# A change to a kernel

A Trainium2 kernel in raw Bass. Each change is traced through the code before it is run; then its result is given, and at the end why.

## The inputs

From the reference program:

~~~python
kernel_name = 'mk_metaformer_d1_conv_nhwc256_r4_10b186'
~~~

The reference program's inputs, by name, type and shape:

~~~text
x: float32 [32, 16, 16, 64]
L0_conv_w_q: float32 [1, 1, 64, 256]
L0_conv_w_k: float32 [1, 1, 64, 256]
L0_conv_w_v: float32 [1, 1, 64, 256]
L0_conv_w_local: float32 [3, 3, 256, 256]
L0_conv_b_local: float32 [256]
L0_conv_w_out: float32 [1, 1, 256, 64]
L0_conv_b_out: float32 [64]
L0_ffn_Wg: float32 [64, 8]
L0_ffn_bg: float32 [8]
L0_ffn_W1: float32 [8, 64, 256]
L0_ffn_b1: float32 [8, 256]
L0_ffn_W2: float32 [8, 256, 64]
L0_ffn_b2: float32 [8, 64]
~~~

## The kernel

This version passes the check below. Parts that the changes do not touch are left out, as marked.

~~~python
import itertools
import numpy as np
import concourse.bass as bass
from concourse import mybir
from contextlib import ExitStack
F32 = mybir.dt.float32
F16 = mybir.dt.float16
U32 = mybir.dt.uint32
ACT = mybir.ActivationFunctionType
ALU = mybir.AluOpType
AX = mybir.AxisListType
B, HI, WI, C = 32, 16, 16, 64
HEADS, DK, WSZ = 8, 32, 8
HC = HEADS * DK
E, HID = 8, 256
P = 128
WT = WSZ * WSZ
NT = B * HI * WI // P
TG = 4
NG = NT // TG
GT = TG * P
IG = GT // (HI * WI)
PAIRS = HEADS // 2
TAPS = 9
PADW = WI + 4
PADH = HI + 2
KH = HID // P
BT = 2 * TG
CLS = E * (E - 1) // 2
CAP = NT * P
DYN = NT - 1
BLOCKS = CLS + DYN
NOROW = NT * P
ROW = 2 * C + 4
# ... lines 35 to 37 left out
REC = R_B2 + C // 2
SLOTS = 22
REACH = 6
LANES = 16
GANG = 4
EPS_C, EPS_T = 1e-6, 1e-5
SCALE = DK ** -0.5
XS = 16.0
WS = 16.0
def at(g, per, extra):
    return g * per + extra
def sh(g, d):
    return g + d
def real(g):
    return 0 <= g < NG
def is_step(g, s):
    return g == s
def tile(g, u):
    return sh(g, u // TG), u % TG
def idx(g, per, extra=0):
    return at(g, per, extra)
def wait(eng, sem, value):
    if value > 0:
        eng.wait_ge(sem, value)
def steps(body, first, last):
    for s in range(first, last + 1):
        body(s)
TP = (TAPS + 1) // 2
QT = NT // 4
LOADS = (0, QT // 2, QT, 2 * QT, 3 * QT, NT)
LAST = NG + 3
BATCH = [(2 * b, 2) for b in range(NG // 2)]
NB = len(BATCH)
LATE = NG // 2 - 3
SHARED = NG // 2 - 2
def stats_slot(b):
    return 4 * (BATCH[b][0] + BATCH[b][1] + 1) + 2
STEADY = dict(norm=(1, 2, 3), halves=(4, 5, 6, 7), low=(6, 8), turned=9, xs=10, gate=11, gate_out=11, logits=11, top=(12, 12),
              index=(13, 13), classes=(13, 14), tanh=15, ranks=15, ranks_out=15, weights=16, place=17,
              send=(18, 19, 20, 21, 22, 23, 24, 25))
PLANS = {b: STEADY for b in range(3)}
# ... lines 79 to 87 left out
def parts(b, step, g, u):
    slots = PLANS[b].get(step, ())
    return [k for k, slot in enumerate(slots if isinstance(slots, tuple) else (slots,)) if stats_slot(b) + slot == 4 * g + u]
def due(step, g, u):
    return [(b, k) for b in range(NB) for k in parts(b, step, g, u)]
EARLY = 5
FIRST = TG * (BATCH[EARLY][0] + BATCH[EARLY][1]) - CLS
REST = DYN - FIRST
HEAD = 7
TABLE = FIRST + 5
def full_of(j):
    if j < FIRST:
        return j
    return j - CLS if j >= FIRST + CLS else None
def block_of(d):
    return d if d < FIRST else d + CLS
PAIR_OF = list(itertools.combinations(range(E), 2))
def groups(b):
    return range(BATCH[b][0], BATCH[b][0] + BATCH[b][1])
def tiles_of(b):
    return range(TG * BATCH[b][0], TG * (BATCH[b][0] + BATCH[b][1]))
def program(nc, x, w_qk, w_vh, w_v, w_local, b_local, w_out, b_out, wg, bg, w1, b2, w2b1, cst, cst16, rows_hbm, out):
    ctx = ExitStack()
    with ctx:
        def sb(name, shape, dt=F32):
            return ctx.enter_context(nc.sbuf_tensor(name, shape, dt))
        def sem(name):
            return ctx.enter_context(nc.semaphore(name))
        ident = sb("ident", [P, P])
        ident16 = sb("ident16", [P, P], F16)
        sel16 = sb("sel16", [P, 2, P], F16)
        both16 = sb("both16", [P, 2, C], F16)
        cst_sb = sb("cst_sb", [P, 6, CLS])
        seq16 = sb("seq16", [P, 2, P], F16)
        ones32 = sb("ones32", [P, CLS])
        wqkT = sb("wqkT", [DK, HEADS, 3, C])
        wvTh = sb("wvTh", [DK, HEADS, C])
        wvT = sb("wvT", [P, 2, C])
        wloc = sb("wloc", [P, 2, TAPS, HC])
        wo_sb = sb("wo_sb", [P, 2, C])
        wo_h = sb("wo_h", [DK, HEADS, C])
        vl = sb("vl", [P, TP, HC])
        vlT = sb("vlT", [P, TP, 2, P])
        rows = sb("rows", [3, P])
        cols = sb("cols", [P, 3])
# ... lines 133 to 141 left out
        x_sb = sb("x_sb", [P, NT, C])
        rowb = sb("rowb", [P, NT, ROW])
        st = sb("st", [P, NT, 6])
        mean = sb("mean", [P, NT])
        rstd = sb("rstd", [P, NT])
        va = sb("va", [P, NT])
        vb = sb("vb", [P, NT])
        vc = sb("vc", [P, NT])
        xn = sb("xn", [P, 2, TG, C])
        xc = sb("xc", [P, 2, TG, C])
        hl = sb("hl", [P, 2, TG, 2, C], F16)
        xsp = sb("xsp", [P, 3, IG, PADH, PADW], F16)
        bd = sb("bd", [P, 2, TG * 2, 2, WT])
        bt = sb("bt", [P, 2, TG * 2, P])
        aa = sb("aa", [P, 2, PAIRS, GT])
        sc = sb("sc", [P, 2, HEADS, WT])
        pe_ = sb("pe_", [P, 2, HEADS, WT])
        pn = sb("pn", [P, 2, HEADS * WT])
        pt = sb("pt", [P, 2, PAIRS, P])
        mx = sb("mx", [P, 2, HEADS])
        sm = sb("sm", [P, 2, HEADS])
        rs = sb("rs", [P, 2, HEADS])
        zs = sb("zs", [P, 2, TG, PAIRS, P])
        ys = sb("ys", [P, 2, GT])
        cv32 = ys[:].rearrange("p b t -> p (b t)")[0:C, 0:TAPS * C]
        tmp = sb("tmp", [P, 2, TG, C])
# ... lines 168 to 196 left out
        zrow = sb("zrow", [P, ROW])
        lastu = sb("lastu", [1, CLS], U32)
        wl = wloc[:].rearrange("p k t o -> p (k t o)")
        w1s = wl[:, 0:E * HID].rearrange("p (e n) -> p e n", e=E)
        b2s = wl[:, E * HID:E * (HID + C)].rearrange("p (e c) -> p e c", e=E)
        rec16 = wrec[:].bitcast(F16)
        row16 = rowb[:].bitcast(F16)
        x1 = rowb[:, :, C:2 * C]
        def records(flat, first, count):
            return [flat[:, first + k * 2 * REC:first + (k + 1) * 2 * REC].rearrange("p (x r) -> p x r", x=2) for k in range(count)]
        zf = zs[:].rearrange("p b t a c -> p (b t a c)")
        xq = bd[:, :, :, 0]
        xw = bt[:, :, :, 0:C]
        xr = zf[:, 0:SLOTS * ROW].rearrange("p (s r) -> p s r", s=SLOTS)
        xt0 = SLOTS * ROW
        xtt = zf[:, xt0:xt0 + 3 * C].bitcast(F16).rearrange("p (s n) -> p s n", s=3)
        ob = bt[:].rearrange("p b t j -> p (b t j)")[:, 0:LANES * C].rearrange("p (s c) -> p s c", s=LANES)
        af = aa[:].rearrange("p b a t -> p (b a t)")
        hh = af[:, 0:2 * 4 * P].rearrange("p (s q n) -> p s q n", s=2, q=4)
        wcur = (records(x_sb[:].rearrange("p t c -> p (t c)"), 0, 4) + records(wl, 0, 5) + records(af, 2 * 4 * P, 3)
                + records(bd[:].rearrange("p b t k j -> p (b t k j)"), 0, 2)
                + [records(t[:].rearrange("p b h j -> p (b h j)"), 0, 1)[0] for t in (sc, pe_, pt)]
                + records(pn[:].rearrange("p b n -> p (b n)"), 0, 1)
                + records(rowb[:].rearrange("p t r -> p (t r)"), 0, 10))
        RING = len(wcur)
        SENT_FROM = RING - 10
        banks = [ctx.enter_context(nc.psum_tensor(f"bank{i}", [P, 512], F32)) for i in range(8)]
# ... lines 224 to 232 left out
        ident_ready = sem("ident_ready")
# ... lines 234 to 236 left out
        wvo_done = sem("wvo_done")
        wvo_ready = sem("wvo_ready")
# ... lines 239 to 260 left out
        xt_done = sem("xt_done")
        xsp_ready = sem("xsp_ready")
        bd_ready = sem("bd_ready")
# ... lines 264 to 266 left out
        dots_done = sem("dots_done")
# ... lines 268 to 281 left out
        x1_ready = sem("x1_ready")
# ... lines 283 to 331 left out
        XSWAP, X16, XT, A0, A1, YT, A2, A3 = range(8)
        turn = [banks[5 + (k + 1) % 3] for k in range(8)]
        a_turn = (A0, A1, A2, A3)
        def rt_bank(b):
            return turn[XT] if b < LATE else turn[XSWAP]
        def gate_words(b):
            return rt_bank(b)[:, 0:TG * BATCH[b][1] * 2 * E]
        def rank_words(b):
            return turn[X16][:, 2 * P:2 * P + (TG * BATCH[b][1] + 1) * CLS]
# ... lines 341 to 345 left out
        def half(bank):
            return bank[:, 0:256].bitcast(F16)
        def weights_of(j):
            if full_of(j) is None:
                lo, hi = PAIR_OF[j - FIRST]
                return wrec[:, lo:hi + 1:hi - lo]
            return wcur[full_of(j) % RING]
        def values_of(eng, words, most):
            _, values = nc.values_load_multi_w_load_instructions(
                words, engines=[eng.engine], min_val=0, max_val=most,
                skip_runtime_bounds_check_because="the table is written on the chip from counts that lie in this range")
            return values
        @block.sync
        def _(sp):
            def load_x(k):
                tiles = slice(LOADS[k], LOADS[k + 1])
                sp.dma_start(x_sb[:, tiles, :], x_tiles[:, tiles, :]).then_inc(x_in[k], 16)
            load_x(0)
            sp.dma_start(wvTh[:], w_vh).then_inc(wv_in, 16)
# ... lines 365 to 384 left out
            for j in range(BLOCKS):
# ... lines 386 to 402 left out
                start = starts[(d if d is not None and d < FIRST else k if d is None else d - FIRST) % GANG]
                sp.dma_start(xr[:, j % SLOTS], rows_hbm[bass.ds(start, P), :]).then_inc(row_in[j % SLOTS], 16)
        @block.gpsimd
        def _(pool):
            nc.gpsimd.memset(ident[:], 0.0).then_inc(pool_step, 1)
            nc.gpsimd.memset(ones32[:], 1.0).then_inc(ident_ready, 1)
            pool.wait_ge(pool_step, 1)
            nc.gpsimd.affine_select(out=ident[:], in_=ident[:], compare_op=ALU.not_equal, fill=1.0, base=0,
                                    pattern=[[-1, P]], channel_multiplier=1).then_inc(ident_ready, 1)
            pool.wait_ge(ident_ready, 2)
            nc.gpsimd.tensor_copy(ident16[:], ident[:]).then_inc(ident_ready, 1)
            for w in range(2):
                pool.wait_ge(ident_ready, 3 + w)
                nc.gpsimd.tensor_copy(sel16[:, w].rearrange("p (k a c) -> p k a c", k=2, c=WSZ),
                                      ident16[:].rearrange("p (a n c) -> p a n c", n=2, c=WSZ)[:, :, w].unsqueeze(1)
                                      .broadcast_to([P, 2, WSZ, WSZ])).then_inc(ident_ready, 1)
            for k in range(2):
                rows_k = slice(k * C, (k + 1) * C)
                pool.wait_ge(ident_ready, 5 + k)
                nc.gpsimd.tensor_copy(both16[rows_k], ident16[rows_k, rows_k].unsqueeze(1).broadcast_to([C, 2, C])).then_inc(ident_ready, 1)
            pool.wait_ge(ident_ready, 7)
            nc.gpsimd.memset(xsp[:], 0.0).then_inc(zeroed, 1)
            nc.gpsimd.memset(half_pow[:], -0.5).then_inc(rows_set, 1)
            nc.gpsimd.memset(zrow[:, 0:2 * C + 2], 0.0).then_inc(rows_set, 1)
            nc.gpsimd.iota(zrow[:, 2 * C + 2:ROW].bitcast(U32), [[0, 2]], base=NOROW, channel_multiplier=0).then_inc(rows_set, 1)
            nc.gpsimd.iota(rowb[:, :, 2 * C + 2:ROW].bitcast(U32), [[P, NT], [0, 2]], base=0, channel_multiplier=1).then_inc(rows_set, 1)
            def before_normalise(g, u):
                if u == 1:
                    wait(pool, norm_ready, at(g, 1, 0))
                    if is_step(g, 2):
                        pool.wait_ge(rstd_ready, 2)
                    if is_step(g, 4):
                        pool.wait_ge(rstd_ready, 3)
                if u == 2:
                    wait(pool, half_ready, at(g, 2, 1))
                    wait(pool, x16_done, at(g, 1, -1))
                    wait(pool, xswap_done, at(g, 1, -1))
            def normalise(g, u):
                b = g % 2
                def of_tile(a):
                    return a[:, bass.ds(idx(g, TG), TG)].unsqueeze(2).broadcast_to([P, TG, C])
                if u == 1:
                    nc.gpsimd.tensor_tensor(xc[:, b], x_sb[:, bass.ds(idx(g, TG), TG), :], of_tile(mean), ALU.subtract).then_inc(half_ready, 1)
                if u == 2:
                    nc.gpsimd.tensor_tensor(xn[:, b], xc[:, b], of_tile(rstd), ALU.mult).then_inc(xn_ready, 1)
                    nc.gpsimd.tensor_tensor(hl[:, b, :, 0, :], xc[:, b], of_tile(rstd), ALU.mult).then_inc(half_ready, 1)
                if u == 3:
                    wait(pool, xn_ready, at(g, 1, 0))
                    wait(pool, half_ready, at(g, 2, 2))
                    nc.gpsimd.tensor_tensor(hl[:, b, :, 1, :], xn[:, b], hl[:, b, :, 0, :], ALU.subtract).then_inc(norm_ready, 1)
            pool_n = [0]
            def link(ins):
                pool_n[0] += 1
                ins.then_inc(ln2_step, 1)
            def linked():
                pool.wait_ge(ln2_step, pool_n[0])
            def token_norm(b, part):
                n = TG * BATCH[b][1]
# ... lines 461 to 463 left out
                if part == 0:
                    wait(pool, stats2_ready, groups(b)[-1] + 1)
                    if b == 0:
                        pool.wait_ge(rows_set, 4)
                    link(nc.gpsimd.tensor_tensor(a, me, mo, ALU.subtract))
                    link(nc.gpsimd.tensor_tensor(v, qe, qo, ALU.add))
# ... lines 470 to 491 left out
            def power(b):
                n = TG * BATCH[b][1]
                pool.wait_ge(power_in, b - SHARED + 1)
                nc.gpsimd.tensor_tensor(vs[:, 3, 0:n], vs[:, 2, 0:n], half_pow[:, 0:n], ALU.pow).then_inc(power_out, 1)
            def low_half(g):
                tiles = slice(g * TG, (g + 1) * TG)
                wait(pool, high2_ready, g + 1)
                nc.gpsimd.tensor_tensor(row16[:, tiles, C:2 * C], xn2[:, g % 2], row16[:, tiles, 0:C],
                                        ALU.subtract).then_inc(norm2_ready, 1)
            def send(b, k):
                t = tiles_of(b)[k]
                if k == 0:
                    wait(pool, pos_ready, b + 1)
                    wait(pool, weights_ready, b + 1)
                    wait(pool, norm2_ready, groups(b)[-1] + 1)
                    if b == 0:
                        pool.wait_ge(filled, 16)
                nc.gpsimd.indirect_dma_start(out=rows_hbm, out_offset=bass.IndirectOffsetOnAxis(ap=posu[:, t:t + 1], axis=0),
                                             in_=rowb[:, t], in_offset=None, bounds_check=CLS * CAP - 1,
                                             oob_is_err=False).then_inc(sent[int(b > EARLY)], 16)
            def body(g):
                nn = sh(g, 2)
                for u in range(TG):
# ... lines 515 to 525 left out
                    if real(t):
                        if real(nn):
                            before_normalise(nn, u)
                            normalise(nn, u)
                        wait(pool, rs_ready, at(t, TG, v + 1))
                        wait(pool, pt_done, at(t, TG, v - 1))
                        nc.gpsimd.tensor_tensor(pn[:, v % 2, :].rearrange("p (h j) -> p h j", h=HEADS), pe_[:, v % 2],
                                                rs[:, v % 2].unsqueeze(2).broadcast_to([P, HEADS, WT]), ALU.mult).then_inc(pn_ready, 1)
# ... lines 534 to 548 left out
            for k in range(LANES):
                pool.wait_ge(stored[k], 16 * len(range(k, BLOCKS, LANES)))
        @block.scalar
        def _(act):
# ... lines 553 to 580 left out
            def second_xs(b):
                n = TG * BATCH[b][1]
                wait(act, xt2_done, b + 1)
                wait(act, gate_done, b)
                nc.scalar.copy(xs2[:, 0:n * P], rt_bank(b)[:].bitcast(F16)[:, 0:n * P]).then_inc(xs2_ready, 1)
            def gate_out(b):
                n = TG * BATCH[b][1]
                wait(act, gate_done, b + 1)
                wait(act, lg_ready, b - 1)
                nc.scalar.copy(gx[:, b % 2, 0:n], gate_words(b).rearrange("p (t k e) -> p t k e", t=n, k=2)).then_inc(gate_out_ready, 1)
            def gate_tanh(b):
                n = TG * BATCH[b][1]
                wait(act, gap_ready, b + 1)
                wait(act, weights_ready, b)
                nc.scalar.activation(th[:, 0:n], gs[:, 2, 0:n], ACT.Tanh, scale=0.5).then_inc(tanh_ready, 1)
            def ranks_out(b):
                n = TG * BATCH[b][1]
                wait(act, rank_done, b + 1)
                wait(act, pos_ready, b)
                nc.scalar.copy(rk[:, 0:n + 1], rank_words(b).rearrange("p (t k) -> p t k", k=CLS)).then_inc(rank_ready, 1)
            def conv_weights_out(u):
                if u == 0:
                    for j in range(2):
                        act.wait_ge(vl_done, j + 1)
                        nc.scalar.copy(vl[:, 2 * j:2 * j + 2], vlb[j][:].rearrange("p (m o) -> p m o", m=2)).then_inc(vl_ready, 1)
                if u == 1:
                    act.wait_ge(vl_done, 3)
                    nc.scalar.copy(vl[0:C, TP - 1], vlb[2][0:C, 0:HC]).then_inc(vl_ready, 1)
                for j in range(2):
                    if u == j + 1:
                        act.wait_ge(vlT_done, j + 1)
                        nc.scalar.copy(vlT[:, 2 * j:2 * j + 2], vltb[j][:].rearrange("p (m a c) -> p m a c", m=2, a=2)).then_inc(vlT_ready, 1)
                if u == 2:
                    act.wait_ge(vlT_done, 3)
                    nc.scalar.copy(vlT[:, TP - 1, :, 0:C], vltb[2][:, 0:2 * C].rearrange("p (a c) -> p a c", a=2)).then_inc(vlT_ready, 1)
                if u == 3:
                    act.wait_ge(cw_done, 1)
# ... lines 618 to 620 left out
            def keys_out(nxt, pr):
                wait(act, a_done, at(nxt, PAIRS, pr + 1))
                wait(act, dots_done, at(nxt, TG, -TG))
                dst = aa[:, nxt % 2, pr, :].rearrange("p (n ty c) -> p ty n c", n=2, c=WSZ)
                nc.scalar.mul(dst, turn[a_turn[pr]][:].rearrange("p (ty n c) -> p ty n c", n=2, c=WSZ), 1.0 / WS).then_inc(a_ready, 1)
            def values_out(g, u):
                t, v = tile(g, u - 4)
                if real(t):
                    wait(act, z_done, at(t, TG, v + 1))
                    wait(act, att_done, at(t, 1, -1))
                    nc.scalar.copy(zs[:, t % 2, v], zb[:].rearrange("p (a b) -> p a b", a=PAIRS)).then_inc(z_ready, 1)
            def body(g):
                nxt = sh(g, 1)
                for u in range(TG):
# ... lines 635 to 644 left out
                    if u == 1 and real(nxt):
# ... lines 646 to 649 left out
                        src = half(turn[X16])
                        nc.scalar.copy(xsp[:, nxt % 3, :, 1:1 + HI, 2:2 + WI],
                                       src.rearrange("p (m y c) -> p m y c", m=IG, y=HI)).then_inc(xsp_ready, 1)
                    t, v = tile(g, u - 3)
                    if real(t):
                        wait(act, pt_done, at(t, TG, v + 1))
                        wait(act, z_done, at(t, TG, v - 1))
                        nc.scalar.copy(pt[:, v % 2], ptb[:].rearrange("p (a b) -> p a b", a=PAIRS)).then_inc(pt_ready, 1)
                    if u == 1 and real(nxt):
                        for b, k in due("ranks_out", g, u):
                            ranks_out(b)
                    if u == 2 and real(nxt):
                        keys_out(nxt, 0)
                        keys_out(nxt, 1)
                    t, v = tile(g, u)
                    if real(t):
                        wait(act, sub_ready, at(t, TG, v + 1))
                        wait(act, pn_ready, at(t, TG, v - 1))
                        wait(act, sum_ready, at(t, TG, v - 1))
                        nc.scalar.activation(pe_[:, v % 2], sc[:, v % 2], ACT.Exp,
                                             scale=SCALE / XS / XS).then_inc(exp_ready, 1)
                    if is_step(g, 0):
                        conv_weights_out(u)
                    if is_step(g, -1) and u == 3:
                        act.wait_ge(sq_in, 2)
# ... lines 675 to 678 left out
                    if is_step(g, 3):
# ... lines 680 to 682 left out
                        if u == 3:
                            nc.scalar.copy(rec16[:, :, 2 * R_B2:2 * REC], b2s).then_inc(w1_high, 1)
                    prv = sh(g, -2)
                    if u == 0 and real(prv):
                        wait(act, att_done, at(prv, 1, 1))
                        wait(act, yt_done, at(prv, 1, -1))
                        nc.scalar.activation(ys[:, prv % 2, :], attb[:], ACT.Identity, scale=1.0 / (XS * WS), bias=ybias[:, 0:1]).then_inc(y_ready, 1)
                    if u == 1 and real(g):
                        wait(act, z_done, at(g, TG, -TG))
                        wait(act, xswap_done, at(g, 1, 1))
                        src = turn[XSWAP][:].rearrange("p (n t c) -> p t n c", n=2, t=TG)
                        nc.scalar.copy(xw[:, g % 2].rearrange("p (t n) c -> p t n c", n=2), src).then_inc(xw_ready, 1)
                    for b, k in due("xs", g, u):
                        if b > 4:
# ... lines 697 to 708 left out
            def rows_t(j):
                wait(act, xt3_done, j + 1)
                wait(act, hid_done, 2 * (j - 2))
                nc.scalar.copy(xtt[:, j % 3], half(xtb[j % 2])[:, 0:P]).then_inc(xt3_ready, 1)
            nc.scalar.activation(ybias[:], ybias[:], ACT.Gelu)
            rows_t(0)
# ... lines 715 to 725 left out
        def _(dve):
            n = [0]
            def link(ins):
                n[0] += 1
                ins.then_inc(dve_step, 1)
                dve.wait_ge(dve_step, n[0])
            rn = [0]
            def rstep(ins):
                rn[0] += 1
                ins.then_inc(route_step, 1)
                return rn[0]
            def rlink(ins):
                dve.wait_ge(route_step, rstep(ins))
            def variance(eps, lo, hi):
                me, qe, mo, qo = (st[:, lo:hi, k] for k in (1, 2, 4, 5))
                m, a, b_, v = (t[:, lo:hi] for t in (mean, va, vb, vc))
                link(nc.vector.tensor_tensor(m, me, mo, ALU.add))
                link(nc.vector.tensor_tensor(a, me, mo, ALU.subtract))
                link(nc.vector.tensor_tensor(b_, qe, qo, ALU.add))
                link(nc.vector.tensor_scalar(m, m, 0.5, None, ALU.mult))
                link(nc.vector.tensor_tensor(a, a, a, ALU.mult))
                link(nc.vector.tensor_scalar(b_, b_, 1.0 / C, eps, ALU.mult, ALU.add))
                link(nc.vector.scalar_tensor_tensor(v, a, 0.25, b_, ALU.mult, ALU.add))
                nc.vector.tensor_copy(a, v).then_inc(sq_in, 1)
            def rsqrt(count, lo, hi):
                r, a, b_, v = (t[:, lo:hi] for t in (rstd, va, vb, vc))
                dve.wait_ge(sq_done, count)
                link(nc.vector.reciprocal(r, b_))
                link(nc.vector.tensor_tensor(b_, r, r, ALU.mult))
                link(nc.vector.tensor_tensor(a, b_, v, ALU.mult))
                link(nc.vector.tensor_scalar(a, a, -0.5 * XS, 1.5 * XS, ALU.mult, ALU.add))
                nc.vector.tensor_tensor(r, r, a, ALU.mult).then_inc(rstd_ready, 1)
                dve.wait_ge(rstd_ready, count)
            def statistics(lo, hi):
                dve.wait_ge(x_in[max(k for k in range(len(x_in)) if LOADS[k] <= lo)], 16)
                for v in range(lo, hi):
                    nc.vector.bn_stats(st[:, v, :], x_sb[:, v, :]).then_inc(stats1_ready, 1)
            statistics(0, QT // 2)
            dve.wait_ge(stats1_ready, QT // 2)
            variance(EPS_C, 0, QT // 2)
            rsqrt(1, 0, QT // 2)
            def normalise(g, src, hb):
                b = g % 2
                for v in range(TG):
                    ins = nc.vector.tensor_scalar(xn[:, b, v], src[:, idx(g, TG, v), :], mean[:, bass.ds(idx(g, TG, v), 1)],
                                                  rstd[:, bass.ds(idx(g, TG, v), 1)], ALU.subtract, ALU.mult)
                ins.then_inc(half_ready, 1)
                wait(dve, half_ready, at(g, 2, hb + 1))
                nc.vector.tensor_copy(hl[:, b, :, 0, :], xn[:, b]).then_inc(half_ready, 1)
                wait(dve, half_ready, at(g, 2, hb + 2))
                nc.vector.tensor_tensor(hl[:, b, :, 1, :], xn[:, b], hl[:, b, :, 0, :],
                                        ALU.subtract).then_inc(norm_ready, 1)
            def gate_logits(b):
                n = TG * BATCH[b][1]
                gl = gx[:, b % 2, 0:n]
                wait(dve, gate_out_ready, b + 1)
                rlink(nc.vector.scalar_tensor_tensor(lg[:, 0:n], gl[:, :, 0], 1.0 / (XS * WS),
                                                     bg_sb[:].unsqueeze(1).broadcast_to([P, n, E]), ALU.mult, ALU.add))
                nc.vector.scalar_tensor_tensor(lg[:, 0:n], gl[:, :, 1], 1.0 / (XS * WS), lg[:, 0:n], ALU.mult, ALU.add).then_inc(lg_ready, 1)
            def top_two(b, k):
                wait(dve, lg_ready, b + 1)
                for v in range(k * TG, (k + 1) * TG):
                    ins = nc.vector.max(top[:, v], lg[:, v])
                rstep(ins)
            def top_index(b, k):
                dve.wait_ge(route_step, rn[0])
                for v in range(k * TG, (k + 1) * TG):
                    ins = nc.vector.max_index(topi[:, v], top[:, v], lg[:, v])
                rstep(ins)
# ... lines 795 to 819 left out
            def weights(b):
                n = TG * BATCH[b][1]
                tiles = slice(tiles_of(b)[0], tiles_of(b)[-1] + 1)
                wait(dve, tanh_ready, b + 1)
                rstep(nc.vector.tensor_scalar(rowb[:, tiles, 2 * C], th[:, 0:n], 0.5, 0.5, ALU.mult, ALU.add))
                nc.vector.tensor_scalar(rowb[:, tiles, 2 * C + 1], th[:, 0:n], -0.5, 0.5, ALU.mult, ALU.add).then_inc(weights_ready, 1)
            def positions(b):
                n = TG * BATCH[b][1]
                tiles = slice(tiles_of(b)[0], tiles_of(b)[-1] + 1)
                wait(dve, rank_ready, b + 1)
                if b == 0:
                    rstep(nc.vector.tensor_copy(cnt[:], cst_sb[:, 1]))
                dve.wait_ge(route_step, rn[0])
                rlink(nc.vector.tensor_tensor(pr_[:, 0:n], rk[:, 0:n], cnt[:].unsqueeze(1).broadcast_to([P, n, CLS]), ALU.add))
                rstep(nc.vector.tensor_tensor(cnt[:], cnt[:], rk[:, n], ALU.add))
                rlink(nc.vector.tensor_tensor(pr_[:, 0:n], pr_[:, 0:n], oh[:, 0:n], ALU.mult))
                with nc.allow_low_precision(reason="one term of each sum is not zero, and it is a whole number below 2 ** 24"):
                    nc.vector.tensor_reduce(posu[:, tiles], pr_[:, 0:n], axis=AX.X, op=ALU.add).then_inc(pos_ready, 1)
# ... lines 838 to 860 left out
            def plain_halves(b, k):
                wait(dve, ln2_ready, b + 1)
                for t in tiles_of(b)[2 * k:2 * k + 2]:
                    g = t // TG
                    if t % TG == 0:
                        wait(dve, norm2_ready, g - 1)
                    rstep(nc.vector.tensor_scalar(xn2[:, g % 2, t % TG], x1[:, t], rstd[:, t:t + 1], nm[:, t:t + 1], ALU.mult, ALU.add))
            def low_half(g):
                tiles = slice(g * TG, (g + 1) * TG)
                dve.wait_ge(route_step, rn[0])
                wait(dve, norm2_ready, g)
                wait(dve, high2_ready, g + 1)
                nc.vector.tensor_tensor(row16[:, tiles, C:2 * C], xn2[:, g % 2], row16[:, tiles, 0:C],
                                        ALU.subtract).then_inc(norm2_ready, 1)
            base, k0 = cst_sb[:, 1], cst_sb[:, 5]
            jcol = cst_sb[:, 4, 0:1]
            def last_blocks():
                dve.wait_ge(route_step, rn[0])
                nc.vector.scalar_tensor_tensor(lastu[:], cnt[0:1], float(-P), base[0:1], ALU.add, ALU.max).then_inc(last_ready, 1)
            def full_blocks(part):
                count_full(part)
                scan_full(full[:])
                pick_class()
                place_blocks()
                split_full(part)
            def count_full(part):
                rstep(nc.vector.tensor_copy(tbl[:, 0:2], cst_sb[:, 2:4]))
                rlink(nc.vector.tensor_tensor(tbl[:, 3], cnt[:], base, ALU.subtract))
                rlink(nc.vector.tensor_scalar(tblu[:, 0], tbl[:, 3], float(P - 1), float(P), ALU.add, ALU.max))
                rlink(nc.vector.tensor_scalar(tblu[:, 1], tblu[:, 0], 7, None, ALU.logical_shift_right))
                rlink(nc.vector.tensor_scalar(full[:], tblu[:, 1], 1.0, None, ALU.subtract))
                if part == 0:
                    rstep(nc.vector.memset(tbl[:, 2], 0.0))
                else:
                    rstep(nc.vector.tensor_copy(tbl[:, 2], took[:]))
                    rlink(nc.vector.tensor_tensor(tbl[:, 8], full[:], took[:], ALU.subtract))
            def scan_full(f):
                rlink(nc.vector.tensor_tensor_scan(tbl[:, 4], ones32[:], f, 0.0, ALU.mult, ALU.add))
                rlink(nc.vector.tensor_scalar(tbl[:, 5], tbl[:, 4], jcol, None, ALU.is_le))
                rstep(nc.vector.reduce_sum(tcol[:, 0:1], tbl[:, 5], axis=AX.X))
                rlink(nc.vector.tensor_tensor(tbl[:, 6], tbl[:, 5], f, ALU.mult))
                rstep(nc.vector.reduce_sum(tcol[:, 1:2], tbl[:, 6], axis=AX.X))
            def pick_class():
                rlink(nc.vector.tensor_scalar(tbl[:, 7], k0, tcol[:, 0:1], None, ALU.is_equal))
                rlink(nc.vector.tensor_tensor(tbl[:, 5:8], tbl[:, 0:3], tbl[:, 7:8].broadcast_to([P, 3, CLS]), ALU.mult))
                rstep(nc.vector.reduce_sum(tb[:, 0:3], tbl[:, 5:8], axis=AX.X))
            def place_blocks():
                rlink(nc.vector.tensor_tensor(tcol[:, 2:3], jcol, tcol[:, 1:2], ALU.subtract))
                rstep(nc.vector.tensor_tensor(tcol[:, 2:3], tcol[:, 2:3], tb[:, 2:3], ALU.add))
                rlink(nc.vector.tensor_scalar(tcol[:, 3:4], tcol[:, 0:1], float(CLS), float(P), ALU.is_lt, ALU.mult))
                rlink(nc.vector.tensor_tensor(tcol[:, 3:4], tcol[:, 3:4], tcol[:, 2:3], ALU.mult))
                rlink(nc.vector.scalar_tensor_tensor(tb[:, 2:3], tcol[:, 0:1], float(CAP), tcol[:, 3:4], ALU.mult, ALU.add))
                nc.vector.memset(tb[:, 3:4], 0.0).then_inc(tb_ready, 1)
            def split_full(part):
                if part == 0:
                    rlink(nc.vector.tensor_tensor(took[:], full[:], tbl[:, 4], ALU.subtract))
                    rlink(nc.vector.tensor_scalar(took[:], took[:], float(FIRST), 0.0, ALU.add, ALU.max))
                    rlink(nc.vector.tensor_tensor(took[:], took[:], full[:], ALU.min))
                else:
                    rstep(nc.vector.tensor_scalar(tbl[:, 4], full[:], float(P), float(P), ALU.mult, ALU.add))
                    rlink(nc.vector.tensor_scalar(tbl[:, 5], full[:], 0.0, None, ALU.is_gt))
                    rlink(nc.vector.tensor_tensor(tbl[:, 4], tbl[:, 4], tbl[:, 3], ALU.subtract))
                    rlink(nc.vector.tensor_tensor(tbl[:, 4], tbl[:, 4], tbl[:, 5], ALU.mult))
                    rlink(nc.vector.tensor_scalar(past[:], tbl[:, 4], jcol, float(NOROW), ALU.is_gt, ALU.mult))
            def read_table(part):
                if part == 0:
                    dve.wait_ge(tb_done, 1)
                bank, first, n = (banks[5], 0, FIRST) if part == 0 else (outb[1], 2 * P, REST)
                nc.vector.tensor_copy(tbu[:, part * FIRST:part * FIRST + n], bank[0:3, first:first + n]).then_inc(table_ready, 1)
                dve.wait_ge(table_ready, part + 1)
# ... lines 931 to 946 left out
            def body(g):
                nxt, prv2, nn = sh(g, 1), sh(g, -2), sh(g, 2)
                if is_step(g, -1):
                    dve.wait_ge(wvo_done, 1)
                    nc.vector.tensor_scalar(wvo[:], banks[0][:, 0:PAIRS * C].rearrange("p (a c) -> p a c", a=PAIRS),
                                            WS, None, ALU.mult).then_inc(wvo_ready, 1)
                if is_step(g, 3):
                    dve.wait_ge(ffn_in, 16 * 4)
# ... lines 955 to 958 left out
                for u in range(TG):
                    t, v = tile(g, u)
                    if real(t):
                        src = dots[v % 2][:].rearrange("p (h j) -> p h j", h=HEADS)
                        wait(dve, dots_done, at(t, TG, v + 1))
                        nc.vector.tensor_reduce(mx[:, v % 2], src, axis=AX.X, op=ALU.max).then_inc(mx_ready, 1)
                        wait(dve, mx_ready, at(t, TG, v + 1))
                        wait(dve, exp_ready, at(t, TG, v - 1))
                        nc.vector.tensor_tensor(sc[:, v % 2], src, mx[:, v % 2].unsqueeze(2).broadcast_to([P, HEADS, WT]),
                                                ALU.subtract).then_inc(sub_ready, 1)
                    t, v = tile(g, u - 1)
                    if real(t):
                        wait(dve, exp_ready, at(t, TG, v + 1))
                        nc.vector.reduce_sum(sm[:, v % 2], pe_[:, v % 2], axis=AX.X).then_inc(sum_ready, 1)
                        wait(dve, sum_ready, at(t, TG, v + 1))
                        wait(dve, pn_ready, at(t, TG, v - 1))
                        nc.vector.reciprocal(rs[:, v % 2], sm[:, v % 2]).then_inc(rs_ready, 1)
                    if u == 1 and real(nxt):
                        b = nxt % 2
                        src = turn[XT][:].rearrange("p (t y n c) -> p t y n c", t=TG, y=WSZ, n=2)
                        dst = xq[:, b].rearrange("p (t n) (y c) -> p t y n c", n=2, y=WSZ)
                        wait(dve, xt_done, at(nxt, 1, 1))
                        wait(dve, dots_done, at(nxt, TG, -TG))
                        nc.vector.tensor_copy(dst, src).then_inc(bd_ready, 1)
                    if u == 2 and real(prv2):
                        src = turn[YT][:].rearrange("p (t k c) -> p t k c", t=TG, k=2)
                        b = prv2 % 2
                        wait(dve, yt_done, at(prv2, 1, 1))
                        xs = x_sb[:, bass.ds(idx(prv2, TG), TG), :]
                        xd = x1[:, bass.ds(idx(prv2, TG), TG), :]
                        nc.vector.tensor_tensor(tmp[:, b], src[:, :, 0], xs, ALU.add).then_inc(x1_ready, 1)
                        wait(dve, x1_ready, at(prv2, 2, 1))
                        nc.vector.tensor_tensor(xd, src[:, :, 1], tmp[:, b], ALU.add).then_inc(x1_ready, 1)
                        wait(dve, x1_ready, at(prv2, 2, 2))
                        for v in range(TG):
                            ins = nc.vector.bn_stats(st[:, idx(prv2, TG, v), :], x1[:, idx(prv2, TG, v), :])
                        ins.then_inc(stats2_ready, 1)
                    if is_step(g, 0) and u == 0:
                        link(nc.vector.memset(ybias[:], 0.0))
                        dve.wait_ge(ybias_done, 1)
                        dve.wait_ge(cols_ready, 1)
                        nc.vector.tensor_tensor(ybias[0:C, :], ptb[0:C, 256:257], cols[0:C, 2:3], ALU.add).then_inc(ybias_ready, 1)
                    if is_step(g, -1) and u == 3:
                        dve.wait_ge(cols_done, 1)
                        nc.vector.tensor_copy(cols[:], ptb[:, 0:3]).then_inc(cols_ready, 1)
# ... lines 1004 to 1071 left out
            def combine(j):
                row = xr[:, j % SLOTS]
                wait(dve, ffn2_done, j + 1)
                wait(dve, stored[j % LANES], 16 * (j // LANES))
                nc.vector.scalar_tensor_tensor(ob[:, j % LANES], outb[j % 2][:, 0:C], row[:, 2 * C:2 * C + 1], row[:, C:2 * C],
                                               ALU.mult, ALU.add).then_inc(comb_step, 1)
                dve.wait_ge(comb_step, j + 1)
                nc.vector.scalar_tensor_tensor(ob[:, j % LANES], outb[j % 2][:, C:2 * C], row[:, 2 * C + 1:2 * C + 2], ob[:, j % LANES],
                                               ALU.mult, ALU.add).then_inc(comb_ready, 1)
            def mask(k):
                j = FIRST + k
                dve.wait_ge(row_in[j % SLOTS], 16 * (j // SLOTS + 1))
                nc.vector.scalar_tensor_tensor(oidx[:, k:k + 1], xr[:, j % SLOTS, 2 * C + 2:2 * C + 3].bitcast(U32), 2 * NOROW - 1,
                                               past[:, k:k + 1], ALU.bitwise_and, ALU.bitwise_or).then_inc(masked, 1)
# ... lines 1086 to 1111 left out
        def _(pe):
            def early_hold(n):
                for _ in range(n):
                    nc.tensor.matmul(banks[2][:, 0:P], ident[:], ident[:], start=True, stop=True)
            pe.wait_ge(ident_ready, 2)
            early_hold(7)
            pe.wait_ge(wqk_in, 16)
# ... lines 1119 to 1122 left out
            pe.wait_ge(wv_in, 32)
            pe.wait_ge(ident_ready, 7)
            pe.wait_ge(wout_in, 32)
            for h in range(HEADS):
# ... lines 1127 to 1167 left out
            def do_a(nxt, pr):
                bank = turn[a_turn[pr]]
                rhs = xsp[:, nxt % 3, :, 1:1 + HI, 2:2 + WI]
                for hv, wsp in enumerate((g_hi, g_lo)):
                    last = nc.tensor.matmul(bank[:], wsp[:, pr * P:(pr + 1) * P], rhs, start=(hv == 0), stop=(hv == 1))
                last.then_inc(a_done, 1)
            def window_read(g):
                for b in range(LATE):
                    if 4 * g - 1 <= stats_slot(b) + PLANS[b]["turned"] <= 4 * g + 2:
                        wait(pe, xs2_ready, b + 1)
                    if 4 * g - 1 <= stats_slot(b) + PLANS[b]["gate"] <= 4 * g + 2:
                        wait(pe, gate_out_ready, b + 1)
            def hold(n):
                for _ in range(n):
                    nc.tensor.matmul(banks[1][:], ident16[:], rec16[:, 0:2, 0:HID], start=True, stop=True)
            def second_xt(b, g):
                wait(pe, norm2_ready, groups(b)[-1] + 1)
                if b < LATE:
                    if real(sh(g, -2)):
                        wait(pe, x1_ready, at(sh(g, -2), 2, 2))
                else:
                    wait(pe, xw_ready, NG)
                    wait(pe, gate_out_ready, b)
                for v, t in enumerate(tiles_of(b)):
                    last = nc.tensor.transpose(rt_bank(b)[:].bitcast(F16)[:, v * P:(v + 1) * P], row16[:, t, 0:2 * C], ident16[:])
                last.then_inc(xt2_done, 1)
            def gate_logits(b, g, u):
                n = TG * BATCH[b][1]
                wait(pe, xs2_ready, b + 1)
                if b < LATE and real(sh(g, -2)):
                    wait(pe, x1_ready, at(sh(g, -2), 2, 2 if u == 3 else 0))
                if b == 0:
                    pe.wait_ge(gatew_ready, 2)
                for v in range(n):
                    last = nc.tensor.matmul(gate_words(b)[:, v * 2 * E:(v + 1) * 2 * E], xs2[:, v * P:(v + 1) * P],
                                            wg_hl[:].rearrange("p k e -> p (k e)"), start=True, stop=True)
                last.then_inc(gate_done, 1)
# ... lines 1205 to 1212 left out
                src = oh[:].rearrange("p t k -> p (t k)")
                nc.tensor.matmul(out_, seq16[:, 0], src[:, 0:(n + 1) * CLS], start=True, stop=False)
                for d in range(1, n + 1):
                    last = nc.tensor.matmul(out_[:, d * CLS:], seq16[:, 1], src[:, 0:(n + 1 - d) * CLS], start=False, stop=(d == n))
                last.then_inc(rank_done, 1)
            def scores_and_values(g, u):
                t, v = tile(g, u)
                tz, vz = tile(g, u - 4)
                if real(t):
                    if v == 0:
                        wait(pe, a_ready, at(t, PAIRS, PAIRS))
                        wait(pe, bd_ready, at(t, 1, 1))
                    wait(pe, sub_ready, at(t, TG, v - 1))
                if real(tz):
                    wait(pe, pt_ready, at(tz, TG, vz + 1))
                    wait(pe, xw_ready, at(tz, 1, 1))
                    wait(pe, z_ready, at(tz, TG, vz))
                zo = zb[:].rearrange("p (a y n c) -> p a y n c", a=PAIRS, y=WSZ, n=2)
                for w in range(2):
                    j0 = (w * TG + v) * WT
                    for k in range(2):
                        same, other = slice(k * C, (k + 1) * C), slice((1 - k) * C, (2 - k) * C)
                        if real(t):
                            scored = nc.tensor.matmul(dots[v % 2][same, w * 2 * P:(w + 1) * 2 * P], xq[same, t % 2, 2 * v + w],
                                                      aa[same, t % 2, :, j0:j0 + WT], start=True, stop=True)
# ... lines 1238 to 1240 left out
                if real(t):
                    scored.then_inc(dots_done, 1)
                if real(tz):
                    valued.then_inc(z_done, 1)
            def taps(prv, lo, hi):
                if lo == 0:
                    wait(pe, y_ready, at(prv, 1, 0))
                    if is_step(prv, 0):
                        pe.wait_ge(cv_in, 16)
                for k in range(lo, hi):
                    rhs = xsp[:, prv % 3, :, k // 3:k // 3 + HI, 1 + k % 3:1 + k % 3 + WI]
                    last = nc.tensor.matmul(attb[:], cv[:, k].rearrange("p a c -> p (a c)"), rhs,
                                            start=(k == 0), stop=False, skip_group_check=True)
                if hi == TAPS:
                    last.then_inc(conv_done, 1)
            def attended(prv):
                wait(pe, z_ready, at(prv, TG, TG))
                for k in range(2):
                    for hf in range(2):
                        pr = 2 * hf + k
                        last = nc.tensor.matmul(attb[hf * C:(hf + 1) * C, :], wvo[:, pr], zs[:, prv % 2, :, pr, :],
                                                start=False, stop=(k == 1), skip_group_check=True)
                last.then_inc(att_done, 1)
            def transposed(g, u):
                t, v = tile(g, u - 3)
                if real(t):
                    wait(pe, pn_ready, at(t, TG, v + 1))
                    wait(pe, pt_ready, at(t, TG, v))
                    if is_step(t, 0) and v == 0:
                        pe.wait_ge(ybias_ready, 1)
                    for pr in range(PAIRS):
                        last = nc.tensor.transpose(ptb[:, pr * P:(pr + 1) * P], pn[:, v % 2, pr * P:(pr + 1) * P], ident[:])
                    last.then_inc(pt_done, 1)
            def body(g):
                nxt, prv, prv2 = sh(g, 1), sh(g, -1), sh(g, -2)
                for u in range(TG):
# ... lines 1277 to 1293 left out
                    if u == 1:
# ... lines 1295 to 1305 left out
                        if real(nxt):
                            wait(pe, xsp_ready, at(nxt, 1, 1))
                            if real(sh(g, -3)):
                                wait(pe, x1_ready, at(sh(g, -3), 2, 2))
                            window_read(g)
                            nc.tensor.matmul(turn[XT][:], both16[:].rearrange("p k c -> p (k c)"), xsp[:, nxt % 3, :, 1:1 + HI, 2:2 + WI],
                                             start=True, stop=True).then_inc(xt_done, 1)
                        for b, k in due("ranks", g, u):
                            if b < 4:
                                wait(pe, xsp_ready, at(nxt, 1, 1))
                                ranks(b, g)
                    if u == 2:
# ... lines 1318 to 1322 left out
                            do_a(nxt, 0)
                            for b, k in due("ranks", g, 1):
                                wait(pe, rank_ready, b + 1)
                            do_a(nxt, 1)
                        if real(prv2):
                            if real(nxt):
                                wait(pe, bd_ready, at(nxt, 1, 1))
                            else:
                                wait(pe, bd_ready, NG)
                                wait(pe, x1_ready, at(prv2, 2, 0))
                            window_read(g)
                            wait(pe, y_ready, at(prv2, 1, 1))
                            for k in range(TG):
                                last = nc.tensor.transpose(turn[YT][:, k * P:(k + 1) * P], ys[:, prv2 % 2, k * P:(k + 1) * P], ident[:])
                            last.then_inc(yt_done, 1)
                            if is_step(prv2, NG - 1):
                                pe.wait_ge(sub_ready, NT)
                                pe.wait_ge(w1_ready, TG)
                                hold(8)
                    if u in (2, 3) and real(prv):
                        taps(prv, 3 * u - 3, 3 * u)
                    if is_step(g, -1) and u == 3:
                        pe.wait_ge(rows_in, 16 * 3)
                        nc.tensor.transpose(ptb[:, 0:3], rows[:], ident[0:3, 0:3]).then_inc(cols_done, 1)
                    if is_step(g, 0):
                        if u == 0:
# ... lines 1349 to 1358 left out
                    for b, k in due("gate", g, u):
                        if b >= LATE:
                            gate_logits(b, g, u)
                        if b == SHARED:
                            hold(4)
                            pe.wait_ge(tb_ready, 1)
                            nc.tensor.transpose(banks[5][0:3, 0:FIRST], tb[0:FIRST, 0:3], ident[0:FIRST, 0:FIRST]).then_inc(tb_done, 1)
                            hold(24)
                        if b == SHARED + 1:
# ... lines 1368 to 1373 left out
            def rows_t(j):
                wait(pe, row_in[j % SLOTS], 16 * (j // SLOTS + 1))
                wait(pe, xt3_ready, j - 1)
                nc.tensor.transpose(half(xtb[j % 2])[:, 0:P], xr[:, j % SLOTS, 0:C].bitcast(F16), ident16[:]).then_inc(xt3_done, 1)
# ... lines 1378 to 1415 left out
_INS = ['L0_conv_w_local', 'L0_conv_b_local', 'L0_conv_w_out',
        'L0_conv_b_out', 'L0_ffn_Wg', 'L0_ffn_bg', 'L0_ffn_W1']
def kernel(**inputs):
# ... lines 1419 to 1425 left out
    laid.update((name, np.ascontiguousarray(inputs[name])) for name in _INS)
# ... lines 1427 to 1441 left out
    for name, a in laid.items():
        a = np.ascontiguousarray(a)
        arrays[f"in_{name}"] = a
        args.append(nc.dram_tensor(f"in_{name}", a.shape, mybir.dt.from_np(a.dtype), kind="ExternalInput").ap())
    args.append(nc.dram_tensor("rows_hbm", ((CLS + 1) * CAP, ROW), F32, kind="Internal").ap())
    args.append(nc.dram_tensor("out", (B * HI * WI, C), F32, kind="ExternalOutput").ap())
# ... lines 1448 to 1451 left out
~~~

## The check

Each version is built for the chip and then run in the instruction-level simulator with its race detector on. The run must end, and the outputs must be finite and agree with the reference within bounds. A version can fail by a data race, a semaphore race, a deadlock, NaN or inf, wrong values, a read of memory that it has not written, or a refusal by the build. The simulator fills memory that was never written with NaN and refuses most reads of bytes that still belong to an earlier tile.

## Change 1, to the kernel above

~~~diff
--- before.py
+++ after.py
@@ -117,6 +117,7 @@
         ident16 = sb("ident16", [P, P], F16)
         sel16 = sb("sel16", [P, 2, P], F16)
         both16 = sb("both16", [P, 2, C], F16)
+        halves32 = sb("halves32", [P, C])
         cst_sb = sb("cst_sb", [P, 6, CLS])
         seq16 = sb("seq16", [P, 2, P], F16)
         ones32 = sb("ones32", [P, CLS])
@@ -420,7 +421,11 @@
                 rows_k = slice(k * C, (k + 1) * C)
                 pool.wait_ge(ident_ready, 5 + k)
                 nc.gpsimd.tensor_copy(both16[rows_k], ident16[rows_k, rows_k].unsqueeze(1).broadcast_to([C, 2, C])).then_inc(ident_ready, 1)
-            pool.wait_ge(ident_ready, 7)
+            for k in range(2):
+                rows_k = slice(k * C, (k + 1) * C)
+                pool.wait_ge(ident_ready, 7 + k)
+                nc.gpsimd.tensor_copy(halves32[rows_k], ident[rows_k, rows_k]).then_inc(ident_ready, 1)
+            pool.wait_ge(ident_ready, 9)
             nc.gpsimd.memset(xsp[:], 0.0).then_inc(zeroed, 1)
             nc.gpsimd.memset(half_pow[:], -0.5).then_inc(rows_set, 1)
             nc.gpsimd.memset(zrow[:, 0:2 * C + 2], 0.0).then_inc(rows_set, 1)
@@ -659,6 +664,10 @@
                         for b, k in due("ranks_out", g, u):
                             ranks_out(b)
                     if u == 2 and real(nxt):
+                        wait(act, xt_done, at(nxt, 1, 1))
+                        wait(act, dots_done, at(nxt, TG, -TG))
+                        nc.scalar.copy(xq[:, nxt % 2].rearrange("p (t n) (y c) -> p t y n c", n=2, y=WSZ),
+                                       turn[XT][:].rearrange("p (t y n c) -> p t y n c", t=TG, y=WSZ, n=2)).then_inc(bd_ready, 1)
                         keys_out(nxt, 0)
                         keys_out(nxt, 1)
                     t, v = tile(g, u)
@@ -973,22 +982,10 @@
                         wait(dve, sum_ready, at(t, TG, v + 1))
                         wait(dve, pn_ready, at(t, TG, v - 1))
                         nc.vector.reciprocal(rs[:, v % 2], sm[:, v % 2]).then_inc(rs_ready, 1)
-                    if u == 1 and real(nxt):
-                        b = nxt % 2
-                        src = turn[XT][:].rearrange("p (t y n c) -> p t y n c", t=TG, y=WSZ, n=2)
-                        dst = xq[:, b].rearrange("p (t n) (y c) -> p t y n c", n=2, y=WSZ)
-                        wait(dve, xt_done, at(nxt, 1, 1))
-                        wait(dve, dots_done, at(nxt, TG, -TG))
-                        nc.vector.tensor_copy(dst, src).then_inc(bd_ready, 1)
                     if u == 2 and real(prv2):
-                        src = turn[YT][:].rearrange("p (t k c) -> p t k c", t=TG, k=2)
-                        b = prv2 % 2
                         wait(dve, yt_done, at(prv2, 1, 1))
-                        xs = x_sb[:, bass.ds(idx(prv2, TG), TG), :]
-                        xd = x1[:, bass.ds(idx(prv2, TG), TG), :]
-                        nc.vector.tensor_tensor(tmp[:, b], src[:, :, 0], xs, ALU.add).then_inc(x1_ready, 1)
-                        wait(dve, x1_ready, at(prv2, 2, 1))
-                        nc.vector.tensor_tensor(xd, src[:, :, 1], tmp[:, b], ALU.add).then_inc(x1_ready, 1)
+                        nc.vector.tensor_tensor(x1[:, bass.ds(idx(prv2, TG), TG), :], turn[YT][:, 0:TG * C].rearrange("p (t c) -> p t c", t=TG),
+                                                x_sb[:, bass.ds(idx(prv2, TG), TG), :], ALU.add).then_inc(x1_ready, 2)
                         wait(dve, x1_ready, at(prv2, 2, 2))
                         for v in range(TG):
                             ins = nc.vector.bn_stats(st[:, idx(prv2, TG, v), :], x1[:, idx(prv2, TG, v), :])
@@ -1332,8 +1329,11 @@
                                 wait(pe, x1_ready, at(prv2, 2, 0))
                             window_read(g)
                             wait(pe, y_ready, at(prv2, 1, 1))
+                            if is_step(prv2, 0):
+                                pe.wait_ge(ident_ready, 9)
                             for k in range(TG):
-                                last = nc.tensor.transpose(turn[YT][:, k * P:(k + 1) * P], ys[:, prv2 % 2, k * P:(k + 1) * P], ident[:])
+                                last = nc.tensor.matmul(turn[YT][:, k * C:(k + 1) * C], ys[:, prv2 % 2, k * P:(k + 1) * P], halves32[:],
+                                                        start=True, stop=True)
                             last.then_inc(yt_done, 1)
                             if is_step(prv2, NG - 1):
                                 pe.wait_ge(sub_ready, NT)
~~~

### Trace

1. The hunks in order.
 - Hunk 1 adds `halves32`, [128, 64] F32, 256 bytes per partition.
 - Hunk 2 adds two Pool copies `ident` → `halves32`. `ident_ready` grows from 7 to 9, and the wait before the `xsp` memset becomes 9.
 - Hunk 3 adds an ACT copy in `u == 2`, from `turn[XT]` into `xq[:, nxt % 2]`, incrementing `bd_ready`.
 - Hunk 4 removes the DVE copy in `u == 1` and folds the two adds from `turn[YT]` into one, with `x1_ready` + 2; `tmp` is no longer used there.
 - Hunk 5 replaces four PE transposes into `turn[YT]` by four matmuls against `halves32`, 64 columns each, and adds a wait on `ident_ready` 9.

2. Are the `ident_ready` counts unambiguous? `ones32` and `affine_select` give 2, `ident16` 3, `sel16` 4 and 5, `both16` 6 and 7. The new copies wait `7 + k` for k = 0, 1 and bring 8 and 9. PE's older `pe.wait_ge(ident_ready, 7)` can be met only by the first seven, because the eighth increment sits behind Pool's own wait for 7. The copies are partition-aligned: rows 0–63 take columns 0–63, and rows 64–127 take columns 64–127. All of `halves32` is thus written, and PE's `pe.wait_ge(ident_ready, 9)` at prv2 = 0 precedes its first read. Later groups follow in PE program order. This closes.

3. Is the sum right? Formerly `src[:, :, 0]` + x + `src[:, :, 1]`, which is ys[c] + ys[64 + c] + x for each token. Now out[token, c] = Σ_p ys[p, token]·halves32[p, c], and column c of `halves32` has ones at rows c and 64 + c: the same sum. Four 64-column outputs fill columns 0–255 of one bank. Each has `start=True` and none accumulates, so clearing the bank's bits does no harm, since the PSUM page of the Trainium skill says that the data stay. `turn[YT][:, 0:TG * C]` reads exactly those columns. The DVE add has one PSUM tensor and one SBUF tensor, with two free dims each.

4. Does `x1_ready` + 2 break a printed wait? For prv2 = 0 the value goes 0 → 2; for 5, 10 → 12; for NG − 1 = 15 (NT = 64, NG = 16), 30 → 32. Printed waits are `at(.., 2, 2)` and `at(.., 2, 0)`, all even; the odd wait went with the removed add. `bn_stats` still waits for 2·prv2 + 2. As to the size of the increment, the Trainium skill's overview gives compute increments as 1 in general, without a refusal of 2, so this stays a small doubt.

5. Bank 5. `turn[k]` is `banks[5 + (k + 1) % 3]`, so XT (2) and YT (5) share bank 5. PE writes XT, and ACT waits `xt_done` nxt + 1 before reading it. PE's YT matmuls wait `bd_ready` nxt + 1, now brought by ACT. DVE waits `yt_done`. The next XT waits x1_ready for sh(g, -3), which is the previous YT read. So ACT's read has PE on both sides, and no bank conflict is left.

6. `xq` slots. For nxt = 0 at g = −1, `dots_done` ≥ −4 is skipped. For nxt = 8 the wait is 28, so all scores of group 6, the former user of slot 0, are done. For nxt = 15 it is 56, group 13, slot 1. The readers wait `bd_ready` t + 1 in `scores_and_values`. Ordered.

7. Can ACT in `u == 2` and PE in `u == 2` wait on each other? PE's YT now needs an ACT instruction that stands behind ACT's `pt` copy for tile 4g − 1. That copy needs `transposed` of that tile on PE. The call site of `transposed` is in left-out lines of `body`, so nothing is concluded from it. The printed part: XT is issued by PE in `u == 1`, `do_a` comes before YT, and ACT's bd copy comes before `keys_out`, so it needs no `a_done`. DVE's `yt_done` wait comes after its `sub_ready` and `rs_ready` work of that u, and the bd copy needs none of what DVE does after that wait. `gate_out` in `u == 1` precedes the bd copy on ACT and needs PE's gate and an earlier `lg_ready` of DVE. No printed cycle exists.

8. Is the new ACT operand legal? Memory is fine: ScalarE reads PSUM and writes SBUF fp32. Shape: the source is t 4, y 8, n 2, c 8. The destination view is `"p (t n) (y c) -> p t y n c"` over [P, 8, 64], whose outer step is 2·WT = 128. Its pairs are t (256, 4), y (8, 8), n (128, 2), c (1, 8). Adjacent dims merge only if one step equals the next step times its count: t/y, 256 against 64, no; y/n, 8 against 256, no; n/c, 128 against 8, no. Four free dims remain, and cannot be reduced in that order.

9. Does an ACTIVATE hold two patterns of four free dims? Every printed ACT copy has at most three: `keys_out` ty, n, c; `xw` t, n, c; `xsp` m, y, c; `gx` t, k, e; `vlT` m, a, c. The only printed four-free-dim operand that needs them belongs to a DVE `tensor_copy`, the line removed. The Trainium skill's architecture page gives 64-byte instructions, and its SBUF page gives an operand as one start address with step/count pairs, the step 16 bits wide. With a 4-byte address and 16-bit counts (the count's width is assumed), a four-pair pattern is 20 bytes and two are 40. Its ScalarE page gives the instruction scale, bias and alpha, 12 more bytes as fp32 immediates, 52 in all. Twelve remain for opcode, function, two dtypes, channel count, accumulator setting and the semaphore fields.

10. Step 9 read against the other side: the SBUF page names a 4-D tensor layout for operands in general, which would admit the copy if ACTIVATE used it. The scalar-operand page, however, names a three-pattern layout as 3-D, so the layout differs per instruction, and one carrying three scalar fields has the least room for four dims. The byte count favours three dims for ACTIVATE without proving it.

11. Remaining places. The copy is plain fp32, so values equal the DVE's. `bd_ready` still has one producer engine and waits of NG = 16 for the tail. SBUF growth is 256 bytes and the total cannot be formed from the printed lines.

12. Weighing. Ordering, slots, banks and arithmetic close on printed lines. Open are the ACT copy's four free dims, certain to be met on the first build if ACTIVATE has three, and two smaller doubts: the unseen place of `transposed`, and the increment of 2. If the version passes, its riskiest access is ACT's read of `turn[XT]`, closed by `wait(pe, bd_ready, at(nxt, 1, 1))`. The forecast leans to a refusal by the build over the operand's dimensions, with a pass not far behind.

Verdict before the run: the build refuses it (chance of passing: 42 in 100).

### Result

The version failed with a data race.

~~~text
PsumBankConflict: PSUM bank conflict (core 0): PE WRITE(bank0) and the earlier DVE READ(bank0) both use PSUM bank 0, partitions 0-31, and nothing orders them: the earlier instruction is DVE instruction #29 and engine PE is only synchronized with DVE instructions through #28.
Prior Instruction I-4440 : DVE TensorScalarPtr wait:S[wvo_done]>=1 out=[dt.float32@wvo_set:[[256, 128], [1, 256]]] in=[dt.float32@bank0_set:[[512, 128], [1, 256]], 16] op0=AluOpType.mult reverse0=False op1=AluOpType.bypass reverse1=False apply_transpose=False is_tensor_scalar_addr=False is_scalar_tensor_tensor=False is_tensor_tensor_scan=False negate_second_output=False  update:S[wvo_ready]++1
Current Instruction I-7676 :  PE Matmult wait:S[bd_ready]>=1 out=[dt.float32@bank0_set:[[512, 64], [1, 256]]] in=[dt.float32@aa_set:[[4096, 64], [512, 4], [1, 64]], dt.float32@bd_set:[[2048, 64], [1, 64]]] start_tensor_calc=True stop_tensor_calc=True tile_size=(64, 64) tile_position=(0, 0) 
~~~

## Trying a fix

The DVE `tensor_scalar` in `body(-1)` reads bank 0 into `wvo`, incrementing `wvo_ready`: instruction #29. PE's `Matmult`, waiting `bd_ready` >= 1, is the first score write into bank 0, from `aa` and `bd`; PE knows DVE only through #28. Formerly DVE itself brought `bd_ready`, by a copy behind the `wvo` read in its queue, so that wait also covered the read. Hunk 3 lets ACT bring the count and hunk 4 removes the DVE copy; ACT waits `xt_done`, which proves nothing about #29. A repair can put the `wvo` read before tile 0's scores on PE. `wvo_ready` 1 states exactly that, and waiting on PE leaves ACT's new copy alone. `attended`, which reads `wvo` and prints no `wvo_ready` wait, follows the scores in PE order and is covered too.

~~~diff
--- before.py
+++ after.py
@@ -1220,4 +1220,6 @@
                         wait(pe, a_ready, at(t, PAIRS, PAIRS))
                         wait(pe, bd_ready, at(t, 1, 1))
+                        if is_step(t, 0):
+                            pe.wait_ge(wvo_ready, 1)
                     wait(pe, sub_ready, at(t, TG, v - 1))
                 if real(tz):
~~~

The wait orders DVE #29 before every score matmul. It adds no cycle: that read needs only `wvo_done`, and PE formerly waited for a DVE copy behind it. Later bank 0 writes keep their `sub_ready` waits, and bank 5 alternates through `bd_ready` and `x1_ready`. What may still show is another order that the DVE's `bd_ready` gave in left-out lines, or a deadlock around the unseen `transposed` call. A pass is likelier than not. Chance of passing: 77 in 100.

The patched version passed the check.

The patched version passed in the simulator; it was not run on a chip. The wait cures the fault: PE's first score matmul now follows the completion of the `wvo` read. It gives up no part of the change and only restores an order that the DVE's `bd_ready` had given. The run also shows no deadlock around `transposed`. It reports no other fault.

## Why change 1 failed

The PSUM page of the Trainium skill decides the case: accesses of two engines are to be guarded by bank × quadrant, not by address. Before the change, one `bd_ready` wait served two purposes. It announced `xq`, and by DVE's queue order, which that page gives as strict FIFO, it also covered the `wvo` scaling at the head of `body(-1)`.

Overlap on a chip raises `PSUM_COLLISION`, mostly with wrong read data, and an earlier PE write would corrupt `wvo`. A chip is exposed; how often the two would meet is not run.

The trace in hindsight. Step 11 passed the deciding place: "`bd_ready` still has one producer engine". The count held, but the engine had changed from DVE to ACT; nothing was asked about what earlier DVE work the old increment had also ordered. Step 6 likewise tested `bd_ready` only for `xq`, and step 5 looked at bank 5 alone, so its "no bank conflict is left" is false of bank 0. Step 12's "Ordering, slots, banks and arithmetic close on printed lines" was therefore false: bank 0 was open.

The line `nc.vector.tensor_scalar(wvo[:], banks[0]...` showed a bank-0 read with no other printed wait by PE, and at t = 0, v = 0 the `sub_ready` wait asks for -1 and is skipped. The binding of `dots` to bank 0 is not printed in the code; the message shows it, since the matmul that reads `aa` and `bd` writes bank 0.

Step 8 counts the four free dims rightly; the estimate of steps 9 and 10 that ACTIVATE holds only three led to the wrong forecast: the failing run got past the build with the four-free-dim ACT copy, and the patched version keeps it and passes. The byte estimate had an assumed count width. Step 4's doubt over the increment of 2 falls the same way, and so does step 7's over the place of `transposed`. The other recounted numbers, 28, 56 and the shared bank 5, hold.

To carry over. When a change moves a semaphore's increment to another engine, list the earlier instructions of the old engine that waiters on it relied on through queue order, PSUM reads of unrelated buffers included. Where no remaining wait still orders one of them, add a wait that does; a wait for a later compute instruction of that engine covers the earlier compute instructions in its queue.
